# A change to a kernel

A Trainium2 kernel in Tile. Each change is traced through the code before it is run; then its result is given, and at the end why.

## The inputs

The reference program's inputs, by name, type and shape:

~~~text
x: float32 [3125, 256]
src: int32 [53125]
dst: int32 [53125]
edge_weight: float32 [53125]
L0_gnn_W0: float32 [128, 256]
L0_gnn_b0: float32 [128]
L0_gnn_W1: float32 [128, 128]
L0_gnn_b1: float32 [128]
L0_mix_wq: float32 [256, 256]
L0_mix_wk: float32 [256, 256]
L0_mix_wv: float32 [256, 256]
L0_mix_wo: float32 [256, 256]
L0_mix_bo: float32 [256]
L0_mix_ln_k_g: float32 [64]
L0_mix_ln_k_b: float32 [64]
L0_mix_ln_v_g: float32 [64]
L0_mix_ln_v_b: float32 [64]
L0_ffn_gate_w: float32 [256, 8]
L0_ffn_gate_b: float32 [8]
L0_ffn_w1: float32 [8, 256, 1024]
L0_ffn_b1: float32 [8, 1024]
L0_ffn_w2: float32 [8, 1024, 256]
L0_ffn_b2: float32 [8, 256]
~~~

## The kernel

This version passes the check below. Parts that the changes do not touch are left out, as marked.

~~~python
from contextlib import ExitStack
import concourse.bass as bass
import concourse.tile as tile
from concourse import mybir
from concourse.masks import make_identity
from concourse._compat import with_exitstack
FP = mybir.dt.float32
BF = mybir.dt.bfloat16
I32 = mybir.dt.int32
AF = mybir.ActivationFunctionType
ALU = mybir.AluOpType
AX = mybir.AxisListType
PSUM = bass.MemoryType.PSUM
P = 128
N = 3125
D = 256
HD = 128
NE = 53125
NT = 25
NP = NT * P
LAST = N - (NT - 1) * P
SW = 512
STRIPS = [(0, 4), (4, 4), (8, 4), (12, 4), (16, 4), (20, 3), (23, 2)]
EL = 125
EK = NE // EL
EW = 5
NWIN = EK // EW
DUMP = NP * NP
GR = 5
NG = N // GR
GC = 125
NC = NG // GC
SLOT = 128
CA = NP // P
GP = GR * CA
GB = 16
NEXP = 8
CAP = 489
CT = [(j * P, min(P, CAP - j * P)) for j in range((CAP + P - 1) // P)]
F = 1024
FC = F // P
XROWS = NEXP * CAP
FAR = 1 << 20
XW = 2 * D + 2
EPS = 1e-5
FMAX = 3.4028234663852886e38
def rows_all(ap, offset, n):
    return bass.AP(tensor=ap.tensor, offset=ap.offset + offset, ap=[[0, P], [1, n]])
@with_exitstack
def gps_layer(ctx: ExitStack, tc: tile.TileContext, a: dict, out: bass.AP):
    nc = tc.nc
    adj = nc.dram_tensor("adj", [NP * NP + EW * P, 1], FP, kind="Internal").ap()
    keys = nc.dram_tensor("keys", [NE], FP, kind="Internal").ap()
    xbuf = nc.dram_tensor("xbuf", [XROWS, XW], FP, kind="Internal").ap()
    adj_rows = adj[0 : NP * NP].rearrange("(c r) one -> c (r one)", r=NP)
    const = ctx.enter_context(tc.tile_pool(name="const", bufs=1))
    keep = ctx.enter_context(tc.tile_pool(name="keep", bufs=1))
    small = ctx.enter_context(tc.tile_pool(name="small", bufs=3))
    ps_acc = ctx.enter_context(tc.tile_pool(name="ps_acc", bufs=4, space=PSUM))
    ps_mm = ctx.enter_context(tc.tile_pool(name="ps_mm", bufs=2, space=PSUM))
    def acc():
        return ps_acc.tile([P, SW], FP, tag="acc", name="acc")
    mm_pools = [ps_mm]
    def mm():
        mm_pools.append(mm_pools.pop(0))
        return mm_pools[-1].tile([P, SW], FP, tag="mm", name="mm")
    ident = const.tile([P, P], FP)
    make_identity(nc, ident)
    eps_t = const.tile([P, 1], FP)
    nc.vector.memset(eps_t, EPS)
    xa = keep.tile([P, NT, D], FP, tag="xa", name="xa")
    xn = keep.tile([P, NT, D], FP, tag="xn", name="xn")
    def load_tiles(dst, src, t0, t1):
        full = min(t1, NT - 1)
        if full > t0:
            nc.scalar.dma_start(
                dst[:, t0:full, :], src[t0 * P : full * P, :].rearrange("(t p) d -> p t d", p=P)
            )
        if t1 == NT:
            nc.scalar.dma_start(dst[:LAST, NT - 1, :], src[(NT - 1) * P : N, :])
    def inv_sqrt(dst, var, nt):
        v = small.tile([P, 4], FP, tag="nv", name="nv")[:, :nt]
        h = small.tile([P, 4], I32, tag="nh", name="nh")[:, :nt]
        t = small.tile([P, 4], FP, tag="nt", name="nt")[:, :nt]
        nc.vector.tensor_scalar(v, var, EPS, None, op0=ALU.add)
        nc.vector.tensor_scalar(h, v.bitcast(I32), 1, None, op0=ALU.arith_shift_right)
        nc.vector.tensor_scalar(
            dst.bitcast(I32), h, -1.0, float(0x5F3759DF), op0=ALU.mult, op1=ALU.add
        )
        for _ in range(3):
            nc.vector.scalar_tensor_tensor(t, dst, -0.5, dst, op0=ALU.mult, op1=ALU.mult)
            nc.vector.tensor_tensor(t, t, v, ALU.mult)
            nc.vector.scalar_tensor_tensor(dst, t, 1.5, dst, op0=ALU.add, op1=ALU.mult)
    def layer_norm(dst, src, nt):
        mv = small.tile([P, 4, 2], FP, tag="mv", name="mv")
        for j in range(nt):
            st = small.tile([P, 6], FP, tag="st", name="st")
            nc.vector.bn_stats(st, src[:, j, :])
            nc.vector.bn_aggr(mv[:, j, :], st)
        rs = small.tile([P, 4], FP, tag="rs", name="rs")
        nc.scalar.activation(rs[:, :nt], mv[:, :nt, 1], AF.Sqrt, bias=eps_t, scale=1.0)
        nc.vector.reciprocal(rs[:, :nt], rs[:, :nt])
        for j in range(nt):
# ... lines 104 to 106 left out
            )
    def transposed(dst, src, nt):
        for d in range(2):
            pt = mm()
            for j in range(nt):
                nc.tensor.transpose(
                    pt[:, j * P : (j + 1) * P], src[:, j, d * P : (d + 1) * P], ident
                )
            nc.scalar.copy(dst[:, d, : nt * P], pt[:, : nt * P])
    def softmax(dst, src, nt, w):
        mx = small.tile([P, 4], FP, tag="mx", name="mx")
# ... lines 118 to 122 left out
        sm = small.tile([P, 4], FP, tag="sm", name="sm")
# ... lines 124 to 128 left out
    def general():
        with ExitStack() as ph:
            build = ph.enter_context(tc.tile_pool(name="g_build", bufs=1))
            wide = ph.enter_context(tc.tile_pool(name="g_wide", bufs=4))
            junk = ph.enter_context(tc.tile_pool(name="g_junk", bufs=2))
            win = ph.enter_context(tc.tile_pool(name="g_win", bufs=4))
            zero = build.tile([P, NP], FP)
            nc.vector.memset(zero, 0.0)
            def key_of(dst, t_src, t_dst):
                ri = build.tile([EL, EK], I32, tag="ri", name="ri")
                ci = build.tile([EL, EK], I32, tag="ci", name="ci")
                nc.sync.dma_start(ri, t_src)
                nc.sync.dma_start(ci, t_dst)
                rf = build.tile([EL, EK], FP, tag="rf", name="rf")
                cf = build.tile([EL, EK], FP, tag="cf", name="cf")
                nc.vector.tensor_copy(rf, ri)
                nc.vector.tensor_copy(cf, ci)
                nc.vector.scalar_tensor_tensor(
                    dst, cf, float(NP), rf, op0=ALU.mult, op1=ALU.add
                )
            key_f = build.tile([EL, EK], FP)
            key_of(key_f, a["src"], a["dst"])
            nc.sync.dma_start(keys.rearrange("(p k) -> p k", k=EK), key_f)
            key_c = build.tile([EL, EK], FP)
            key_of(key_c, a["src_c"], a["dst_c"])
            di = build.tile([EL, EK], I32)
# ... lines 155 to 158 left out
            to_dump = build.tile([EL, EK], FP)
            nc.vector.tensor_copy(to_dump, di)
            nc.vector.tensor_sub(to_dump, to_dump, key_c)
            ei = build.tile([EL, EW * EL], I32)
            nc.gpsimd.iota(ei, pattern=[[1, EW * EL]], base=0, channel_multiplier=-1)
            later = build.tile([EL, EW * EL], BF)
            nc.vector.tensor_scalar(later, ei, 0.0, None, op0=ALU.is_gt)
            sums = build.tile([EL, EK], FP)
            idx = build.tile([EL, EK], I32)
# ... lines 168 to 172 left out
            def window(w):
                kb = wide.tile([P, EW * EL], FP, tag="kb", name="kb")
                vb = wide.tile([P, EW * EL], FP, tag="vb", name="vb")
                nc.sync.dma_start(kb, rows_all(keys, w * EW * EL, EW * EL))
                nc.sync.dma_start(vb, rows_all(a["edge_weight"], w * EW * EL, EW * EL))
                seen = win.tile([EL, EW], FP, tag="seen", name="seen")
                for j in range(EW):
# ... lines 180 to 182 left out
                    jk = junk.tile([EL, EW * EL], FP, tag="jk", name="jk")
# ... lines 184 to 188 left out
                    jb = junk.tile([EL, EW * EL], BF, tag="jb", name="jb")
# ... lines 190 to 214 left out
    g_pool = att_scope.enter_context(tc.tile_pool(name="g_pool", bufs=1, side="right"))
    att = att_scope.enter_context(tc.tile_pool(name="att", bufs=1, side="right"))
    g = g_pool.tile([P, NT, HD], FP)
    xnT = att.tile([P, 2, NP], FP)
    w_kv = att.tile([P, 2, 2 * D], FP)
    w_q = att.tile([P, 2, D], FP)
    w_o = att.tile([P, 2, D], FP)
    ln_g = att.tile([P, 8, 64], FP)
    ln_b = att.tile([P, 8, 64], FP)
    b_o = att.tile([P, D], FP)
    kvT = att.tile([P, 2, P], FP)
    kvo = att.tile([P, 2, D], FP)
    w_mix = att.tile([P, 2, D], FP)
    with ExitStack() as ph:
        build = ph.enter_context(tc.tile_pool(name="build", bufs=1))
        early = ExitStack()
        find = early.enter_context(tc.tile_pool(name="find", bufs=1))
        prep = early.enter_context(tc.tile_pool(name="prep", bufs=NC))
        tab_i = find.tile([EL, EK + 1], I32)
        tab = find.tile([EL, EK + 2], FP)
# ... lines 235 to 240 left out
        fi = find.tile([P, 1], I32)
        nc.gpsimd.iota(fi, pattern=[[0, 1]], base=0, channel_multiplier=EK)
        ti = find.tile([P, NG], I32)
        nc.gpsimd.iota(ti, pattern=[[GR, NG]], base=0, channel_multiplier=0)
        gi = find.tile([P, NC], I32)
        nc.gpsimd.iota(gi, pattern=[[GR * GC, NC]], base=0, channel_multiplier=GR)
        si = find.tile([P, P], I32)
        nc.gpsimd.iota(si, pattern=[[1, P]], base=0, channel_multiplier=0)
        thr = find.tile([P, NG], FP)
        nc.vector.tensor_copy(thr, ti)
        g_thr = build.tile([P, NC], FP)
        nc.vector.tensor_copy(g_thr, gi)
        steps_f = build.tile([P, P], FP)
        nc.vector.tensor_copy(steps_f, si)
        ones_f = find.tile([P, EK], FP)
# ... lines 256 to 259 left out
        part = find.tile([EL, NG], FP)
# ... lines 261 to 264 left out
        start = find.tile([GC, NC], FP)
        lt = find.tile([GC, EK], FP)
        first = find.tile([GC, NC], FP)
# ... lines 268 to 277 left out
        some = find.tile([GC, NC], FP)
# ... lines 279 to 284 left out
        start_i = find.tile([GC, NC], I32)
# ... lines 286 to 289 left out
        weights = a["edge_weight"].rearrange("(e one) -> e one", one=1)
        edge = build.tile([P, 4, NG], FP)
        matched = find.tile([GC, NC], FP)
        runs = []
        for c in range(NC):
            q = prep.tile([GC, 4, SLOT], FP, tag="q", name="q")
            ends = prep.tile([GC, 2, SLOT], I32, tag="ends", name="ends")
# ... lines 297 to 311 left out
        for c, (q, ends) in enumerate(runs):
            cut = prep.tile([GC, 2, SLOT], I32, tag="cut", name="cut")
# ... lines 314 to 324 left out
            hit = prep.tile([GC, SLOT], FP, tag="hit", name="hit")
# ... lines 326 to 339 left out
        total = mm()
        nc.tensor.matmul(total[:1, :NC], ones_f[:GC, 0:1], matched, start=True, stop=True)
        found = find.tile([1, 1], FP)
        nc.vector.tensor_reduce(found, total[:1, :NC], AX.X, ALU.add)
        found_i = keep.tile([1, 1], I32, tag="found", name="found")
        nc.vector.tensor_copy(found_i, found)
        early.close()
        ps_b = ph.enter_context(tc.tile_pool(name="ps_b", bufs=2, space=PSUM))
        sel = ph.enter_context(tc.tile_pool(name="sel", bufs=3))
        stage = ph.enter_context(tc.tile_pool(name="stage", bufs=2))
        def batch(g0):
            ng = min(GB, NG - g0)
            row, blk, cell, val = (edge[:, i, g0 : g0 + ng, None] for i in range(4))
            in_row = sel.tile([P, GB, GR], FP, tag="in_row", name="in_row")[:, :ng]
# ... lines 354 to 358 left out
            in_blk = sel.tile([P, GB, CA], FP, tag="in_blk", name="in_blk")[:, :ng]
# ... lines 360 to 363 left out
            lhs = sel.tile([P, GB, GR, CA], FP, tag="lhs", name="lhs")[:, :ng]
            nc.vector.tensor_tensor(
                lhs, in_row[:, :, :, None].to_broadcast([P, ng, GR, CA]),
                in_blk[:, :, None, :].to_broadcast([P, ng, GR, CA]), ALU.mult,
            )
            rhs = sel.tile([P, GB, P], FP, tag="rhs", name="rhs")[:, :ng]
# ... lines 370 to 373 left out
            st = stage.tile([P, GB, P], FP, tag="st", name="st_rows")
            for j0 in range(0, ng, 4):
                nj = min(4, ng - j0)
                k = g0 // 4 + j0 // 4
                p = ps_b.tile([P, SW], FP, tag="b", name="b") if k % 3 == 2 else acc()
                for j in range(nj):
                    nc.tensor.matmul(
                        p[:GP, j * P : (j + 1) * P], lhs[:, j0 + j], rhs[:, j0 + j],
                        start=True, stop=True,
                    )
                nc.scalar.copy(
                    st[:GP, j0 : j0 + nj, :],
                    p[:GP, : nj * P].rearrange("p (g b) -> p g b", b=P),
                )
            rows = adj[g0 * GP * P : (g0 + ng) * GP * P, :].rearrange(
                "(g p b) one -> p g (b one)", p=GP, b=P
            )
            nc.sync.dma_start(rows[:112], st[:112, :ng, :])
            nc.sync.dma_start(rows[112:GP], st[112:GP, :ng, :])
        nc.scalar.dma_start(w_kv, a["wkv"].rearrange("(c p) n -> p c n", p=P))
        nc.scalar.dma_start(w_q, a["wq"].rearrange("(c p) n -> p c n", p=P))
        nc.scalar.dma_start(w_o, a["woT"].rearrange("(c p) n -> p c n", p=P))
        nc.scalar.dma_start(b_o, rows_all(a["bo"], 0, D))
        for i, (gain, bias) in enumerate((("ln_k_g", "ln_k_b"), ("ln_v_g", "ln_v_b"))):
            for dst, name in ((ln_g, gain), (ln_b, bias)):
                v = a[name]
                nc.scalar.dma_start(
                    dst[:, 4 * i : 4 * i + 4, :],
                    bass.AP(tensor=v.tensor, offset=v.offset, ap=[[0, P], [0, 4], [1, 64]]),
                )
        nc.vector.memset(kvT, 0.0)
        for w in range(0, NG, GB):
            batch(w)
    found_v = nc.values_load(found_i[0:1, 0:1], min_val=0, max_val=NE)
    with tc.If(found_v < NE):
        general()
    w0T = const.tile([P, 2, HD], FP)
    nc.sync.dma_start(w0T, a["w0T"].rearrange("(c p) n -> p c n", p=P))
    w1T = const.tile([P, HD], FP)
    nc.sync.dma_start(w1T, a["w1T"])
    b0 = const.tile([P, 1], FP)
    nc.sync.dma_start(b0, a["b0"].rearrange("(p one) -> p one", one=1))
    b1 = const.tile([P, HD], FP)
    nc.sync.dma_start(b1, rows_all(a["b1"], 0, HD))
    gate_w = const.tile([P, 2, NEXP], FP)
    nc.sync.dma_start(gate_w, a["gate_w"].rearrange("(c p) n -> p c n", p=P))
    gate_b = const.tile([P, NEXP], FP)
    nc.sync.dma_start(gate_b, rows_all(a["gate_b"], 0, NEXP))
    f_b1 = const.tile([P, NEXP, FC], FP)
    nc.sync.dma_start(f_b1, a["f_b1"].rearrange("p (e f) -> p e f", f=FC))
    ones = const.tile([P, P], FP)
    nc.vector.memset(ones, 1.0)
    gate_c = const.tile([P, 2, NEXP], FP)
    pm = mm()
    for d in range(2):
        nc.tensor.matmul(pm[:, :NEXP], ones, gate_w[:, d, :], start=(d == 0), stop=(d == 1))
    nc.vector.scalar_tensor_tensor(
        gate_c, pm[:, None, :NEXP].to_broadcast([P, 2, NEXP]), -1.0 / D, gate_w,
        op0=ALU.mult, op1=ALU.add,
    )
    ri = const.tile([P, P], I32)
    nc.gpsimd.iota(ri, pattern=[[1, P]], base=0, channel_multiplier=-1)
    upto = const.tile([P, P], FP)
    nc.vector.tensor_scalar(upto, ri, 0.0, None, op0=ALU.is_ge)
    pi = const.tile([P, NEXP], I32)
    nc.gpsimd.iota(pi, pattern=[[-1, NEXP]], base=NEXP, channel_multiplier=0)
    rev = const.tile([P, NEXP], FP)
    nc.vector.tensor_copy(rev, pi)
    qi = const.tile([1, NEXP], I32)
    nc.gpsimd.iota(qi, pattern=[[CAP, NEXP]], base=-1, channel_multiplier=0)
    run = const.tile([P, NEXP], FP)
    nc.vector.memset(run, 0.0)
    nc.vector.tensor_copy(run[:1, :], qi)
    tok = const.tile([P, NT], I32)
    nc.gpsimd.iota(tok, pattern=[[P, NT]], base=0, channel_multiplier=1)
    s_idx = const.tile([P, NT], I32)
    gnn = ctx.enter_context(ExitStack())
    hold = gnn.enter_context(tc.tile_pool(name="hold", bufs=1))
    apool = gnn.enter_context(tc.tile_pool(name="apool", bufs=4))
    zpool = gnn.enter_context(tc.tile_pool(name="zpool", bufs=2))
    kvp = att_scope.enter_context(tc.tile_pool(name="kvp", bufs=2, side="right"))
    hT = hold.tile([P, 2, NP], FP)
    nc.vector.memset(hT[:, :, N:], 0.0)
    empty = hold.tile([P, XW], FP)
    nc.vector.memset(empty, 0.0)
    nc.vector.memset(empty[:, 2 * D + 1 : 2 * D + 2].bitcast(I32), NP)
    n = NEXP * CAP // P
    nc.gpsimd.dma_start(
        xbuf[: n * P, :].rearrange("(p t) d -> p t d", p=P),
        empty[:, None, :].to_broadcast([P, n, XW]),
    )
    nc.gpsimd.dma_start(xbuf[n * P :, :], empty[: NEXP * CAP - n * P, :])
    CH = 5
    def spmm(s, stationary, n, between=lambda i: None):
        t0, nt = STRIPS[s]
        c0, w = t0 * P, min(nt * P, N - t0 * P)
        ps = [acc() for _ in range(n)]
        for q in range(NT // CH):
            at = apool.tile([P, CH, SW], FP, tag="at", name="at")
            r0, full = q * CH * P, min(CH, (N - q * CH * P) // P)
            nc.sync.dma_start(
                at[:, :full, :w],
                adj_rows[r0 : r0 + full * P, c0 : c0 + w].rearrange("(c p) r -> p c r", p=P),
            )
            if full < CH:
                nc.sync.dma_start(at[:LAST, full, :w], adj_rows[r0 + full * P : N, c0 : c0 + w])
            for i in range(CH):
                c = q * CH + i
                k = P if c < NT - 1 else LAST
                for d in range(n):
                    nc.tensor.matmul(
                        ps[d][:, :w], stationary(c, d)[:k], at[:k, i, :w],
                        start=(c == 0), stop=(c == NT - 1),
                    )
            between(s * (NT // CH) + q)
        return ps
    ps_kv = att_scope.enter_context(tc.tile_pool(name="ps_kv", bufs=1, space=PSUM))
    pk = [ps_kv.tile([P, P], FP, tag=f"kv{hp}", name=f"pk{hp}") for hp in range(2)]
    def kv_tile(t):
        pkv = mm()
        for d in range(2):
            nc.tensor.matmul(
                pkv, xnT[:, d, t * P : (t + 1) * P], w_kv[:, d, :],
                start=(d == 0), stop=(d == 1),
            )
        p3 = pkv.rearrange("p (h d) -> p h d", d=64)
        mean = small.tile([P, 8], FP, tag="kmean", name="kmean")
        nc.vector.tensor_reduce(mean, p3, AX.X, ALU.add)
        nc.vector.tensor_scalar_mul(mean, mean, 1.0 / 64.0)
        kv = kvp.tile([P, 8, 64], FP, tag="kv", name="kv")
# ... lines 504 to 506 left out
        sq = kvp.tile([P, 8, 64], FP, tag="sq", name="sq")
        nc.scalar.activation(sq, kv, AF.Square, scale=0.125)
        rs = small.tile([P, 8], FP, tag="krs", name="krs")
        nc.vector.tensor_reduce(rs, sq, AX.X, ALU.add)
        nc.scalar.activation(rs, rs, AF.Sqrt, bias=eps_t, scale=1.0)
# ... lines 512 to 516 left out
        for hp in range(2):
# ... lines 518 to 520 left out
            )
    def mix_weights():
        for hp in range(2):
            for s in range(2):
# ... lines 525 to 530 left out
        for i in range(2):
# ... lines 532 to 537 left out
            nc.vector.tensor_copy(w_mix[:, i, :], p[:, :D])
    def mix_tiles(t0, nt):
        p = mm()
        for j in range(nt):
# ... lines 542 to 556 left out
    steps += [lambda t=t: mix_tiles(t, min(2, NT - t)) for t in range(0, NT, 2)]
    def beside(i):
        if i < len(steps) and steps[i]:
            steps[i]()
    for s, (t0, nt) in enumerate(STRIPS):
        c0, w = t0 * P, min(nt * P, N - t0 * P)
        ps = spmm(s, lambda c, d: xn[:, c, d * P : (d + 1) * P], 2, beside)
        nc.vector.tensor_copy(hT[:, 0, c0 : c0 + w], ps[0][:, :w])
        nc.scalar.copy(hT[:, 1, c0 : c0 + w], ps[1][:, :w])
        pg = mm()
        for j in range(nt):
            for d in range(2):
                nc.tensor.matmul(
                    pg[:, j * HD : (j + 1) * HD],
                    hT[:, d, c0 + j * P : c0 + (j + 1) * P], w0T[:, d, :],
                    start=(d == 0), stop=(d == 1),
                )
        nc.vector.tensor_copy(
            g[:, t0 : t0 + nt, :], pg[:, : nt * HD].rearrange("p (t d) -> p t d", d=HD)
        )
    late = keep.tile([P, NT, D], FP, tag="xn", name="late")
    s0, h_hi = late[:, :, :HD], late[:, :, HD:]
    def padded(p, t0, nt, func, **how):
        w = min(nt * P, N - t0 * P)
        zT = zpool.tile([P, SW], FP, tag="zT", name="zT")
        if w < nt * P:
            nc.vector.memset(zT[:, w : nt * P], 0.0)
        nc.scalar.activation(zT[:, :w], p[:, :w], func, **how)
        return zT
    for s, (t0, nt) in enumerate(STRIPS):
        (p,) = spmm(s, lambda c, d: g[:, c, :], 1, lambda i: beside(i + len(STRIPS) * NT // CH))
        zT = padded(p, t0, nt, AF.Identity, bias=b0, scale=1.0)
        pz = mm()
        for j in range(nt):
            nc.tensor.transpose(
                pz[:, j * P : (j + 1) * P], zT[:, j * P : (j + 1) * P], ident
            )
        softmax(
            s0[:, t0 : t0 + nt, :], pz[:, : nt * P].rearrange("p (t d) -> p t d", d=HD), nt, HD
        )
        lo = zpool.tile([P, 4, HD], FP, tag="lo", name="lo")
        for j in range(0, nt, 2):
            m = min(2, nt - j)
            t = t0 + j
            pt = mm()
            for i in range(m):
                for d in range(2):
                    nc.tensor.transpose(
                        pt[:, i * D + d * P : i * D + (d + 1) * P],
                        hT[:, d, (t + i) * P : (t + i + 1) * P], ident,
                    )
            h3 = pt[:, : m * D].rearrange("p (t d) -> p t d", d=D)
            nc.scalar.copy(h_hi[:, t : t + m, :], h3[:, :, HD:])
            nc.vector.tensor_tensor(
                lo[:, j : j + m, :], h3[:, :, :HD], s0[:, t : t + m, :], ALU.add
            )
        nc.scalar.activation(lo[:, :nt, :], lo[:, :nt, :], AF.Tanh)
        x = xa[:, t0 : t0 + nt, :HD]
        nc.vector.tensor_tensor(x, x, lo[:, :nt, :], ALU.add)
    att_scope.close()
    mm_pools.append(ctx.enter_context(tc.tile_pool(name="ps_m2", bufs=2, space=PSUM)))
    wts = ctx.enter_context(tc.tile_pool(name="wts", bufs=2, side="right"))
    def expert_weights(e):
        w1 = wts.tile([P, 2, F], FP, tag="w1", name="w1")
        nc.scalar.dma_start(w1, a["f_w1"][e].rearrange("(c p) f -> p c f", p=P))
        w2 = wts.tile([P, FC, D], FP, tag="w2", name="w2")
        nc.scalar.dma_start(w2, a["f_w2"][e].rearrange("(c p) d -> p c d", p=P))
        b2 = wts.tile([P, D], FP, tag="b2", name="b2")
        nc.scalar.dma_start(b2, rows_all(a["f_b2"], e * D, D))
        return w1, w2, b2
    ahead = [expert_weights(e) for e in range(2)]
    strip = gnn.enter_context(tc.tile_pool(name="strip", bufs=2))
    rpool = gnn.enter_context(tc.tile_pool(name="rpool", bufs=3))
    for s, (t0, nt) in enumerate(STRIPS):
        tiles = slice(t0, t0 + nt)
        def st(tag):
            return small.tile([P, 4, NEXP], FP, tag=tag, name=tag)[:, :nt, :]
        def st1(tag):
            return small.tile([P, 4], FP, tag=tag, name=tag)[:, :nt]
        def wide_(v):
            return v[:, :, None].to_broadcast([P, nt, NEXP])
        rows = rpool.tile([P, 4, XW], FP, tag="rows", name="rows")[:, :nt, :]
        x = rows[:, :, D : 2 * D]
        nc.scalar.copy(x[:, :, :HD], xa[:, tiles, :HD])
        nc.gpsimd.tensor_copy(rows[:, :, 2 * D + 1].bitcast(I32), tok[:, tiles])
        stats = small.tile([P, 4, 2, 6], FP, tag="stats", name="stats")
        for j in range(nt):
            nc.vector.bn_stats(stats[:, j, 0, :], x[:, j, :HD])
        (p,) = spmm(s, lambda c, d: s0[:, c, :], 1)
        zT = padded(p, t0, nt, AF.Copy)
        pz = mm()
        for j in range(nt):
            nc.tensor.matmul(
                pz[:, j * HD : (j + 1) * HD], zT[:, j * P : (j + 1) * P], w1T,
                start=True, stop=True,
            )
        s1 = strip.tile([P, 4, HD], FP, tag="s1", name="s1")[:, :nt, :]
        nc.vector.tensor_tensor(
            s1, pz[:, : nt * HD].rearrange("p (t d) -> p t d", d=HD),
            b1[:, None, :].to_broadcast([P, nt, HD]), ALU.add,
        )
        mx = st1("mx1")
        nc.vector.tensor_reduce(mx, s1, AX.X, ALU.max, negate=True)
        sm = st1("sm1")
        for j in range(nt):
            nc.scalar.activation(
                s1[:, j, :], s1[:, j, :], AF.Exp, bias=mx[:, j : j + 1], scale=1.0,
                accum_out=sm[:, j : j + 1],
            )
        nc.vector.reciprocal(sm, sm)
        for j in range(nt):
            nc.vector.scalar_tensor_tensor(
                s1[:, j, :], s1[:, j, :], sm[:, j : j + 1], h_hi[:, t0 + j, :],
                op0=ALU.mult, op1=ALU.add,
            )
        nc.scalar.activation(s1, s1, AF.Tanh)
        nc.vector.tensor_tensor(x[:, :, HD:], xa[:, tiles, HD:], s1, ALU.add)
        xT = strip.tile([P, 2, SW], FP, tag="xT", name="xT")
        transposed(xT, x, nt)
        pg = mm()
        for j in range(nt):
            for d in range(2):
                nc.tensor.matmul(
                    pg[:, j * NEXP : (j + 1) * NEXP], xT[:, d, j * P : (j + 1) * P],
                    gate_c[:, d, :], start=(d == 0), stop=(d == 1),
                )
        mv = small.tile([P, 4, 2], FP, tag="mv", name="mv")[:, :nt, :]
        for j in range(nt):
            nc.vector.bn_stats(stats[:, j, 1, :], x[:, j, HD:])
            nc.vector.bn_aggr(mv[:, j, :], stats[:, j, :, :])
        rs = st1("rs2")
        inv_sqrt(rs, mv[:, :, 1], nt)
        logit = st("logit")
        nc.vector.tensor_tensor(
            logit, pg[:, : nt * NEXP].rearrange("p (t e) -> p t e", e=NEXP), wide_(rs), ALU.mult
        )
        nc.vector.tensor_tensor(
            logit, logit, gate_b[:, None, :].to_broadcast([P, nt, NEXP]), ALU.add
        )
        top = st1("top")
        nc.vector.tensor_reduce(top, logit, AX.X, ALU.max)
        oh = st("oh")
        nc.vector.tensor_tensor(oh, logit, wide_(top), ALU.is_ge)
        nc.vector.tensor_tensor(oh, oh, rev[:, None, :].to_broadcast([P, nt, NEXP]), ALU.mult)
        first = st1("first")
        nc.vector.tensor_reduce(first, oh, AX.X, ALU.max)
        nc.vector.tensor_tensor(oh, oh, wide_(first), ALU.is_equal)
        pp = mm()[:, : nt * NEXP]
        p3 = pp.rearrange("p (t e) -> p t e", e=NEXP)
        nc.tensor.matmul(
            pp, ones, run[:, None, :].to_broadcast([P, nt, NEXP]), start=True, stop=False
        )
        for j in range(nt - 1):
            nc.tensor.matmul(
                p3[:, j + 1 :, :], ones,
                oh[:, j : j + 1, :].to_broadcast([P, nt - 1 - j, NEXP]), start=False, stop=False,
            )
        nc.tensor.matmul(pp, upto, oh, start=False, stop=True)
        nmr = st1("nmr")
        nc.vector.scalar_tensor_tensor(
            nmr, mv[:, :, 0], -1.0, rs, op0=ALU.mult, op1=ALU.mult
        )
        for j in range(nt):
            nc.scalar.activation(
                rows[:, j, :D], x[:, j, :], AF.Identity, bias=nmr[:, j : j + 1],
                scale=rs[:, j : j + 1],
            )
        nc.vector.tensor_tensor(logit, logit, wide_(top), ALU.subtract)
        nc.scalar.activation(logit, logit, AF.Exp)
        end = st1("end")
        nc.vector.tensor_scalar(
            end, first, -float(CAP), float((NEXP + 1) * CAP), op0=ALU.mult, op1=ALU.add
        )
        took = st("took")
        nc.vector.tensor_tensor(took, oh, p3, ALU.mult)
        row = st1("row")
        nc.vector.tensor_reduce(row, took, AX.X, ALU.add)
        nc.vector.tensor_tensor(end, row, end, ALU.is_ge)
        nc.vector.scalar_tensor_tensor(
            s_idx[:, tiles], end, float(FAR), row, op0=ALU.mult, op1=ALU.add
        )
        sm = st1("sm2")
        nc.vector.tensor_reduce(sm, logit, AX.X, ALU.add)
        nc.vector.reciprocal(rows[:, :, 2 * D], sm)
        for j in range(nt):
            nc.vector.tensor_tensor(run, run, oh[:, j, :], ALU.add)
        for j in range(nt):
            t = t0 + j
            n = P if t < NT - 1 else LAST
            sc = nc.gpsimd.indirect_dma_start(
                out=xbuf,
                out_offset=bass.IndirectOffsetOnAxis(ap=s_idx[:n, t : t + 1], axis=0),
                in_=rows[:n, j, :],
                in_offset=None,
                bounds_check=XROWS - 1,
                oob_is_err=False,
            )
            tc.declare_no_dep(sc.ins, group="slots", reason="tokens have rows of their own")
            tc.add_to_no_dep_group("slots", sc.ins)
        full = min(nt, NT - 1 - t0)
        nc.sync.dma_start(
            out[t0 * P : (t0 + full) * P, :].rearrange("(t p) d -> p t d", p=P), x[:, :full, :]
        )
        if full < nt:
            nc.sync.dma_start(out[(t0 + full) * P : N, :], x[:LAST, full, :])
    gnn.close()
    with ExitStack() as ph:
        ffn = ph.enter_context(tc.tile_pool(name="ffn", bufs=2))
        fin = ph.enter_context(tc.tile_pool(name="fin", bufs=3))
        fc1 = ph.enter_context(tc.tile_pool(name="fc1", bufs=1))
        lim = fc1.tile([P, 3], FP)
        nc.vector.memset(lim[:, 0:1], 1e4)
        nc.vector.memset(lim[:, 1:2], -1e4)
        nc.vector.memset(lim[:, 2:3], 0.0)
        for e in range(NEXP):
            w1, w2, b2 = ahead[e] if e < 2 else expert_weights(e)
            r0, r1 = e * CAP, (e + 1) * CAP
            rw = r0 + CT[-1][0]
            xe = ffn.tile([P, 4, XW], FP, tag="xe", name="xe")
            nc.sync.dma_start(xe[:, :3, :], xbuf[r0:rw, :].rearrange("(t p) d -> p t d", p=P))
            nc.sync.dma_start(xe[: CT[-1][1], 3, :], xbuf[rw:r1, :])
            xeT = ffn.tile([P, 2, CAP], FP, tag="xeT", name="xeT")
            for d in range(2):
                pt = mm()
                for j, (c0, n) in enumerate(CT):
                    nc.tensor.transpose(
                        pt[:, c0 : c0 + n], xe[:n, j, d * P : (d + 1) * P], ident[:n, :n]
                    )
                nc.scalar.copy(xeT[:, d, :], pt[:, :CAP])
            hm = ffn.tile([P, FC, CAP], FP, tag="hm", name="hm")
            for f in range(FC):
                p = acc()
                for d in range(2):
                    nc.tensor.matmul(
                        p[:, :CAP], w1[:, d, f * P : (f + 1) * P], xeT[:, d, :],
                        start=(d == 0), stop=(d == 1),
                    )
                nc.scalar.activation(
                    hm[:, f, :], p[:, :CAP], AF.Relu, bias=f_b1[:, e, f : f + 1], scale=1.0
                )
            for j, (c0, n) in enumerate(CT):
                p = mm()
                for f in range(FC):
                    nc.tensor.matmul(
                        p[:n, :D], hm[:, f, c0 : c0 + n], w2[:, f, :],
                        start=(f == 0), stop=(f == FC - 1),
                    )
                y = fin.tile([P, D], FP, tag="y", name="y")[:n]
                nc.vector.tensor_tensor(y, p[:n, :D], b2[:n], ALU.add)
                nc.scalar.activation(y, y, AF.Copy, scale=xe[:n, j, 2 * D : 2 * D + 1])
                for i in range(3):
                    mk = fin.tile([P, D], I32, tag="mk", name="mk")[:n]
                    if i == 0:
                        nc.vector.tensor_scalar(mk, y, FMAX, None, op0=ALU.is_gt)
                    elif i == 1:
                        nc.vector.tensor_scalar(mk, y, -FMAX, None, op0=ALU.is_lt)
                    else:
                        nc.vector.tensor_tensor(mk, y, y, ALU.not_equal)
                    nc.vector.copy_predicated(y, mk, lim[:n, i : i + 1].to_broadcast([n, D]))
                nc.vector.tensor_tensor(y, y, xe[:n, j, D : 2 * D], ALU.add)
                sc = nc.gpsimd.indirect_dma_start(
                    out=out,
                    out_offset=bass.IndirectOffsetOnAxis(
                        ap=xe[:n, j, 2 * D + 1 : 2 * D + 2].bitcast(I32), axis=0
                    ),
                    in_=y,
                    in_offset=None,
                    bounds_check=N - 1,
                    oob_is_err=False,
                )
                tc.declare_no_dep(sc.ins, group="out", reason="tokens have rows of their own")
                tc.add_to_no_dep_group("out", sc.ins)
def kernel(**inputs):
    import numpy as np
    import concourse.bacc as bacc
    from concourse.bass_utils import run_bass_kernel_spmd
    v = {k: np.asarray(x) for k, x in inputs.items()}
    by_column = lambda x: x.reshape(EK, EL).T
    laid = {
        "x": v["x"],
        "src": v["src"].reshape(EL, EK),
        "dst": v["dst"].reshape(EL, EK),
        "src_c": by_column(v["src"]),
        "dst_c": by_column(v["dst"]),
        "edge_weight": v["edge_weight"],
        "w0T": v["L0_gnn_W0"].T,
        "b0": v["L0_gnn_b0"],
        "w1T": v["L0_gnn_W1"].T,
        "b1": v["L0_gnn_b1"],
        "wq": v["L0_mix_wq"],
        "wkv": np.concatenate([v["L0_mix_wk"].T, v["L0_mix_wv"].T], axis=1),
        "woT": v["L0_mix_wo"].T,
        "bo": v["L0_mix_bo"],
        "ln_k_g": v["L0_mix_ln_k_g"],
        "ln_k_b": v["L0_mix_ln_k_b"],
        "ln_v_g": v["L0_mix_ln_v_g"],
        "ln_v_b": v["L0_mix_ln_v_b"],
        "gate_w": v["L0_ffn_gate_w"],
        "gate_b": v["L0_ffn_gate_b"],
        "f_w1": v["L0_ffn_w1"],
        "f_b1": v["L0_ffn_b1"].reshape(NEXP, FC, P).transpose(2, 0, 1).reshape(P, NEXP * FC),
        "f_w2": v["L0_ffn_w2"],
        "f_b2": v["L0_ffn_b2"].reshape(NEXP * D),
    }
    nc = bacc.Bacc("TRN2", target_bir_lowering=False, num_devices=1)
    arrays, args = {}, {}
    for name, x in laid.items():
        x = np.ascontiguousarray(x)
        arrays[f"in_{name}"] = x
        args[name] = nc.dram_tensor(
            f"in_{name}", x.shape, mybir.dt.from_np(x.dtype), kind="ExternalInput"
        ).ap()
    out = nc.dram_tensor("out_0", (N, D), FP, kind="ExternalOutput").ap()
    with tile.TileContext(nc) as tc:
        gps_layer(tc, args, out)
    r = run_bass_kernel_spmd(nc, [arrays], core_ids=[0])
    return r.results[0]["out_0"]
~~~

## The check

Each version is built for the chip and then run in the instruction-level simulator with its race detector on. The run must end, and the outputs must be finite and agree with the reference within bounds. A version can fail by a data race, a semaphore race, a deadlock, NaN or inf, wrong values, a read of memory that it has not written, or a refusal by the build. The simulator fills memory that was never written with NaN and refuses most reads of bytes that still belong to an earlier tile. Tile gives a tile its slot at its first write; tiles of one tag take their slots in the order in which the code first writes them, while other ready work may be reordered; a deadlock over slots is found when the kernel is built.

## Change 1, to the kernel above

~~~diff
--- before.py
+++ after.py
@@ -36,7 +36,8 @@
 GB = 16
 NEXP = 8
 CAP = 489
-CT = [(j * P, min(P, CAP - j * P)) for j in range((CAP + P - 1) // P)]
+HALF = 2 * P
+BIG = 4
 F = 1024
 FC = F // P
 XROWS = NEXP * CAP
@@ -419,8 +420,6 @@
     nc.sync.dma_start(gate_w, a["gate_w"].rearrange("(c p) n -> p c n", p=P))
     gate_b = const.tile([P, NEXP], FP)
     nc.sync.dma_start(gate_b, rows_all(a["gate_b"], 0, NEXP))
-    f_b1 = const.tile([P, NEXP, FC], FP)
-    nc.sync.dma_start(f_b1, a["f_b1"].rearrange("p (e f) -> p e f", f=FC))
     ones = const.tile([P, P], FP)
     nc.vector.memset(ones, 1.0)
     gate_c = const.tile([P, 2, NEXP], FP)
@@ -447,6 +446,12 @@
     tok = const.tile([P, NT], I32)
     nc.gpsimd.iota(tok, pattern=[[P, NT]], base=0, channel_multiplier=1)
     s_idx = const.tile([P, NT], I32)
+    ki = const.tile([1, NEXP], I32)
+    nc.gpsimd.iota(
+        ki, pattern=[[-8 * CAP - 1, NEXP]], base=8 + NEXP - 1, channel_multiplier=0
+    )
+    key_base = const.tile([1, NEXP], FP)
+    nc.vector.tensor_copy(key_base, ki)
     gnn = ctx.enter_context(ExitStack())
     hold = gnn.enter_context(tc.tile_pool(name="hold", bufs=1))
     apool = gnn.enter_context(tc.tile_pool(name="apool", bufs=4))
@@ -615,16 +620,23 @@
         nc.vector.tensor_tensor(x, x, lo[:, :nt, :], ALU.add)
     att_scope.close()
     mm_pools.append(ctx.enter_context(tc.tile_pool(name="ps_m2", bufs=2, space=PSUM)))
-    wts = ctx.enter_context(tc.tile_pool(name="wts", bufs=2, side="right"))
-    def expert_weights(e):
+    wts_0 = ctx.enter_context(tc.tile_pool(name="wts_0", bufs=1, side="right"))
+    f_w1 = a["f_w1"].rearrange("e (c p) f -> p e c f", p=P)
+    f_w2 = a["f_w2"].rearrange("e (c p) d -> p e c d", p=P)
+    f_b2 = a["f_b2"].rearrange("(e d) -> e d", d=D)
+    f_b1 = a["f_b1"].rearrange("p (e f) -> p e f", f=FC)
+    def expert_weights(wts, e):
+        one = bass.ds(e, 1)
         w1 = wts.tile([P, 2, F], FP, tag="w1", name="w1")
-        nc.scalar.dma_start(w1, a["f_w1"][e].rearrange("(c p) f -> p c f", p=P))
+        nc.scalar.dma_start(w1[:, None], f_w1[:, one])
         w2 = wts.tile([P, FC, D], FP, tag="w2", name="w2")
-        nc.scalar.dma_start(w2, a["f_w2"][e].rearrange("(c p) d -> p c d", p=P))
-        b2 = wts.tile([P, D], FP, tag="b2", name="b2")
-        nc.scalar.dma_start(b2, rows_all(a["f_b2"], e * D, D))
-        return w1, w2, b2
-    ahead = [expert_weights(e) for e in range(2)]
+        nc.scalar.dma_start(w2[:, None], f_w2[:, one])
+        b1_e = wts.tile([P, FC], FP, tag="b1_e", name="b1_e")
+        nc.scalar.dma_start(b1_e[:, None], f_b1[:, one])
+        b2_e = wts.tile([P, D], FP, tag="b2_e", name="b2_e")
+        nc.scalar.dma_start(b2_e[:, None], f_b2[one, :].partition_broadcast(P))
+        return w1, w2, b1_e, b2_e
+    ahead = expert_weights(wts_0, 0)
     strip = gnn.enter_context(tc.tile_pool(name="strip", bufs=2))
     rpool = gnn.enter_context(tc.tile_pool(name="rpool", bufs=3))
     for s, (t0, nt) in enumerate(STRIPS):
@@ -635,34 +647,34 @@
             return small.tile([P, 4], FP, tag=tag, name=tag)[:, :nt]
         def wide_(v):
             return v[:, :, None].to_broadcast([P, nt, NEXP])
+        stats = small.tile([P, 4, 2, 6], FP, tag="stats", name="stats")
+        for j in range(nt):
+            nc.vector.bn_stats(stats[:, j, 0, :], xa[:, t0 + j, :HD])
+        (p,) = spmm(s, lambda c, d: s0[:, c, :], 1)
+        zT = padded(p, t0, nt, AF.Copy)
+        pz = mm()
+        for j in range(nt):
+            nc.tensor.matmul(
+                pz[:, j * HD : (j + 1) * HD], zT[:, j * P : (j + 1) * P], w1T,
+                start=True, stop=True,
+            )
+        s1 = strip.tile([P, 4, HD], FP, tag="s1", name="s1")[:, :nt, :]
+        nc.vector.tensor_tensor(
+            s1, pz[:, : nt * HD].rearrange("p (t d) -> p t d", d=HD),
+            b1[:, None, :].to_broadcast([P, nt, HD]), ALU.add,
+        )
+        mx = st1("mx1")
+        nc.vector.tensor_reduce(mx, s1, AX.X, ALU.max, negate=True)
+        sm = st1("sm1")
+        for j in range(nt):
+            nc.scalar.activation(
+                s1[:, j, :], s1[:, j, :], AF.Exp, bias=mx[:, j : j + 1], scale=1.0,
+                accum_out=sm[:, j : j + 1],
+            )
         rows = rpool.tile([P, 4, XW], FP, tag="rows", name="rows")[:, :nt, :]
         x = rows[:, :, D : 2 * D]
         nc.scalar.copy(x[:, :, :HD], xa[:, tiles, :HD])
         nc.gpsimd.tensor_copy(rows[:, :, 2 * D + 1].bitcast(I32), tok[:, tiles])
-        stats = small.tile([P, 4, 2, 6], FP, tag="stats", name="stats")
-        for j in range(nt):
-            nc.vector.bn_stats(stats[:, j, 0, :], x[:, j, :HD])
-        (p,) = spmm(s, lambda c, d: s0[:, c, :], 1)
-        zT = padded(p, t0, nt, AF.Copy)
-        pz = mm()
-        for j in range(nt):
-            nc.tensor.matmul(
-                pz[:, j * HD : (j + 1) * HD], zT[:, j * P : (j + 1) * P], w1T,
-                start=True, stop=True,
-            )
-        s1 = strip.tile([P, 4, HD], FP, tag="s1", name="s1")[:, :nt, :]
-        nc.vector.tensor_tensor(
-            s1, pz[:, : nt * HD].rearrange("p (t d) -> p t d", d=HD),
-            b1[:, None, :].to_broadcast([P, nt, HD]), ALU.add,
-        )
-        mx = st1("mx1")
-        nc.vector.tensor_reduce(mx, s1, AX.X, ALU.max, negate=True)
-        sm = st1("sm1")
-        for j in range(nt):
-            nc.scalar.activation(
-                s1[:, j, :], s1[:, j, :], AF.Exp, bias=mx[:, j : j + 1], scale=1.0,
-                accum_out=sm[:, j : j + 1],
-            )
         nc.vector.reciprocal(sm, sm)
         for j in range(nt):
             nc.vector.scalar_tensor_tensor(
@@ -761,48 +773,79 @@
             nc.sync.dma_start(out[(t0 + full) * P : N, :], x[:LAST, full, :])
     gnn.close()
     with ExitStack() as ph:
-        ffn = ph.enter_context(tc.tile_pool(name="ffn", bufs=2))
+        wts = ph.enter_context(tc.tile_pool(name="wts", bufs=3))
+        ffn = ph.enter_context(tc.tile_pool(name="ffn", bufs=3))
         fin = ph.enter_context(tc.tile_pool(name="fin", bufs=3))
         fc1 = ph.enter_context(tc.tile_pool(name="fc1", bufs=1))
         lim = fc1.tile([P, 3], FP)
         nc.vector.memset(lim[:, 0:1], 1e4)
         nc.vector.memset(lim[:, 1:2], -1e4)
         nc.vector.memset(lim[:, 2:3], 0.0)
-        for e in range(NEXP):
-            w1, w2, b2 = ahead[e] if e < 2 else expert_weights(e)
-            r0, r1 = e * CAP, (e + 1) * CAP
-            rw = r0 + CT[-1][0]
-            xe = ffn.tile([P, 4, XW], FP, tag="xe", name="xe")
-            nc.sync.dma_start(xe[:, :3, :], xbuf[r0:rw, :].rearrange("(t p) d -> p t d", p=P))
-            nc.sync.dma_start(xe[: CT[-1][1], 3, :], xbuf[rw:r1, :])
-            xeT = ffn.tile([P, 2, CAP], FP, tag="xeT", name="xeT")
+        total = mm()
+        nc.tensor.matmul(total[:, :NEXP], ones, run, start=True, stop=True)
+        order = fc1.tile([1, NEXP], FP)
+        nc.vector.scalar_tensor_tensor(
+            order, total[:1, :NEXP], 8.0, key_base, op0=ALU.mult, op1=ALU.add
+        )
+        nc.vector.max(order, order)
+        key_i = fc1.tile([1, NEXP], I32)
+        nc.vector.tensor_copy(key_i, order)
+        id_i = fc1.tile([1, NEXP], I32)
+        nc.vector.tensor_scalar(id_i, key_i, NEXP - 1, None, op0=ALU.bitwise_and)
+        nc.vector.tensor_scalar(id_i, id_i, -1.0, float(NEXP - 1), op0=ALU.mult, op1=ALU.add)
+        few = fc1.tile([1, 1], I32)
+        nc.vector.tensor_scalar(
+            few, key_i[:, BIG : BIG + 1], float(8 * HALF + 8), None, op0=ALU.is_lt
+        )
+        def tokens(row, slots):
+            xe = ffn.tile([P, 2, XW], FP, tag="xe", name="xe")
+            n = slots // P
+            nc.sync.dma_start(
+                xe[:, :n, :], xbuf[bass.ds(row, n * P), :].rearrange("(t p) d -> p t d", p=P)
+            )
+            if n * P < slots:
+                nc.sync.dma_start(
+                    xe[: slots - n * P, n, :], xbuf[bass.ds(row + n * P, slots - n * P), :]
+                )
+            return xe
+        def turned(xe, slots):
+            tiles = [(c, min(P, slots - c)) for c in range(0, slots, P)]
+            xeT = ffn.tile([P, 2, HALF], FP, tag="xeT", name="xeT")
+            pt = mm()
             for d in range(2):
-                pt = mm()
-                for j, (c0, n) in enumerate(CT):
+                for j, (c, n) in enumerate(tiles):
                     nc.tensor.transpose(
-                        pt[:, c0 : c0 + n], xe[:n, j, d * P : (d + 1) * P], ident[:n, :n]
+                        pt[:, d * HALF + c : d * HALF + c + n],
+                        xe[:n, j, d * P : (d + 1) * P], ident[:n, :n],
                     )
-                nc.scalar.copy(xeT[:, d, :], pt[:, :CAP])
-            hm = ffn.tile([P, FC, CAP], FP, tag="hm", name="hm")
+            nc.scalar.copy(
+                xeT[:, :, :slots], pt.rearrange("p (d s) -> p d s", d=2)[:, :, :slots]
+            )
+            return xeT
+        def inner(xeT, w1, b1_e, slots):
+            hm = ffn.tile([P, FC, HALF], FP, tag="hm", name="hm")
             for f in range(FC):
                 p = acc()
                 for d in range(2):
                     nc.tensor.matmul(
-                        p[:, :CAP], w1[:, d, f * P : (f + 1) * P], xeT[:, d, :],
+                        p[:, :slots], w1[:, d, f * P : (f + 1) * P], xeT[:, d, :slots],
                         start=(d == 0), stop=(d == 1),
                     )
                 nc.scalar.activation(
-                    hm[:, f, :], p[:, :CAP], AF.Relu, bias=f_b1[:, e, f : f + 1], scale=1.0
-                )
-            for j, (c0, n) in enumerate(CT):
+                    hm[:, f, :slots], p[:, :slots], AF.Relu, bias=b1_e[:, f : f + 1], scale=1.0
+                )
+            return hm
+        def outer(hm, xe, w2, b2_e, slots):
+            for j, c in enumerate(range(0, slots, P)):
+                n = min(P, slots - c)
                 p = mm()
                 for f in range(FC):
                     nc.tensor.matmul(
-                        p[:n, :D], hm[:, f, c0 : c0 + n], w2[:, f, :],
+                        p[:n, :D], hm[:, f, c : c + n], w2[:, f, :],
                         start=(f == 0), stop=(f == FC - 1),
                     )
                 y = fin.tile([P, D], FP, tag="y", name="y")[:n]
-                nc.vector.tensor_tensor(y, p[:n, :D], b2[:n], ALU.add)
+                nc.vector.tensor_tensor(y, p[:n, :D], b2_e[:n], ALU.add)
                 nc.scalar.activation(y, y, AF.Copy, scale=xe[:n, j, 2 * D : 2 * D + 1])
                 for i in range(3):
                     mk = fin.tile([P, D], I32, tag="mk", name="mk")[:n]
@@ -826,6 +869,43 @@
                 )
                 tc.declare_no_dep(sc.ins, group="out", reason="tokens have rows of their own")
                 tc.add_to_no_dep_group("out", sc.ins)
+        def work(halves):
+            held = []
+            for weights, xe, slots in halves:
+                w1, w2, b1_e, b2_e = weights
+                xeT = turned(xe, slots)
+                if held:
+                    outer(*held)
+                held = [inner(xeT, w1, b1_e, slots), xe, w2, b2_e, slots]
+            outer(*held)
+        gate = tokens(0, HALF)
+        row_i = fc1.tile([1, NEXP], I32)
+        behind = fc1.tile([1, NEXP], FP)
+        nc.vector.tensor_scalar(
+            behind, gate[:1, 0, :NEXP], 0.0, 0.0, op0=ALU.is_lt, op1=ALU.mult
+        )
+        nc.vector.scalar_tensor_tensor(
+            behind, id_i, float(CAP), behind, op0=ALU.mult, op1=ALU.add
+        )
+        nc.vector.tensor_scalar(row_i, behind, float(HALF), None, op0=ALU.add)
+        def second(r):
+            e = nc.scalar.value_load(id_i[0:1, r : r + 1], min_val=0, max_val=NEXP - 1)
+            row = nc.sync.value_load(
+                row_i[0:1, r : r + 1], min_val=HALF, max_val=HALF + (NEXP - 1) * CAP
+            )
+            return expert_weights(wts, e), tokens(row, CAP - HALF), CAP - HALF
+        few_v = nc.values_load(few[0:1, 0:1], min_val=0, max_val=1)
+        with tc.If(few_v < 1):
+            work(second(r) for r in range(BIG, NEXP))
+        def halves():
+            for e in range(NEXP):
+                yield (
+                    expert_weights(wts, e) if e else ahead,
+                    gate if e == 0 else tokens(e * CAP, HALF), HALF,
+                )
+            for r in range(BIG):
+                yield second(r)
+        work(halves())
 def kernel(**inputs):
     import numpy as np
     import concourse.bacc as bacc
~~~

### Trace

1. Hunks in order.
- `CT` goes; `HALF = 256`, `BIG = 4` arrive.
- The const tile `f_b1` goes; the name becomes a DRAM view.
- New `ki`, `key_base` [1, 8] in `const`.
- `wts` (bufs 2) becomes `wts_0` (bufs 1); `expert_weights` slices with `bass.ds(e, 1)` and adds tags `b1_e`, `b2_e`; `ahead` is expert 0 only.
- Strip loop: `bn_stats` reads `xa`; the `rows` block moves below the Exp loop.
- FFN: `wts`, `ffn` at bufs 3; `total` (tag mm), `order`, `key_i`, `id_i`, `few`; helpers `tokens`, `turned`, `inner`, `outer`.
- `work`, `gate`, `behind`, `row_i`, `second`, a `tc.If`, `halves`.

2. Strip loop. The old `x[:, j, :HD]` was a copy of `xa[:, t0 + j, :HD]`, so the statistics match. `xa` is last written in the previous loop. The first reader of `x` is `transposed(xT, x, nt)`, after both halves are written. `rows` still exists before `rows[:, j, :D]` is written. Closed.

3. Key arithmetic. `run` row 0 starts at `e * CAP - 1` and gains `oh`. `ones` sums the partitions, so `total[e] = 489e - 1 + cnt_e`. `ki[e] = 15 - 3913e`. Then `order = 8 * total + ki = 8 * cnt_e + 7 - e`. For e = 7: 27384 - 8 + 15 - 27391 + 8cnt = 8cnt. The low three bits are `7 - e`, and `id_i = 7 - (key & 7) = e`. Keys are distinct and at most 25607, exact in fp32.

4. Do the padding rows of tile 24 spoil `run`? `LAST` = 53, so 75 rows are padding, and `run` adds `oh` on all 128 partitions. They only arrive at the last tile, after all real tokens. A count can therefore only be too high, which keeps the later test conservative. `is_equal` yields 0 or 1, so `run` stays finite. `run` is final before `total` reads it.

5. `nc.vector.max(order, order)`. The result is used as eight values in descending order. The Trainium skill, "VectorE: DVE Perf Modes", describes Max8 as eight comparators, one per slice; the skill does not say whether in-place use is accepted or what the order is. Input and output are the same eight elements exactly. This stays open as a build risk. `bitwise_and` is int32 to int32 with an integer immediate, alone in its instruction; the existing `arith_shift_right` has that form.

6. `few`. The threshold is 8 * 256 + 8 = 2056, so `few = 1` when the rank 4 count is at most 256. Then ranks 4 to 7 have no token beyond slot 255, and `for r in range(BIG)` covers ranks 0 to 3. When `few = 0` the `If` handles ranks 4 to 7. Every expert's first half is always run. With 3200 counted rows the mean is 400, so either branch is possible, and both cover all tokens.

7. Second-half rows. `row = 489e + 256`, slots = 233, `n` = 1. The loads are rows `row..row+127` and `xe[:105, 1]` from `row+128..row+232`. For e = 7: row = 3679, last row 3911 = `XROWS - 1`. The `max_val` is 256 + 3423 = 3679. In bounds. Unfilled slots hold zeros and the index `NP`, which `bounds_check=N - 1` drops.

8. `turned`. For 256 slots `pt` columns 0..511 are all written. For 233 slots, d = 0 writes 0..127 and 128..232, d = 1 writes 256..488. The copy reads `[:, :, :233]` of each half, exactly those. `inner` reads `xeT[:, d, :slots]`; `outer` reads `hm[:, f, 128:233]` and `xe[:105, 1]`. All written. Each `outer` group has its own mm tile, and each `inner` group its own acc tile.

9. Are the dynamic reads of `xbuf` ordered after the scatters? `gate = tokens(0, HALF)` reads `xbuf` statically, after every scatter with `out=xbuf`. `behind = (gate < 0) * 0.0` is zero for any value, NaN included, because the comparison comes first. `row_i` depends on `behind`, the `value_load` on `row_i`, and the DMA on that register. The chain closes the order. `e` is loaded on the scalar engine and used by `nc.scalar.dma_start`; `row` is loaded on sync and used by `nc.sync.dma_start`.

10. Slots of tag `xe` inside the `If`. `gate` is written before the block and last read after it, so it holds one of three slots throughout. Two remain. `work` runs `second(4)`, `turned`, `inner`; then `second(5)` takes the last slot, `turned`, `outer(4)`, `inner(5)`; then `second(6)` needs a slot, and `xe` of rank 4 is freed by `outer(4)`, written earlier in program order. Two slots suffice. `wts` has three slots with two live; `hm` of rank 4 is read by `outer(4)` before `inner(5)`. `total` is released once `order` is written, before the block. No cycle.

11. Slots after the block. Expert 0 uses `gate` and `ahead`. Expert 1 loads `xe` and `wts` tiles, then `outer(0)` frees `gate`. At expert 4, experts 3 and 4 are live and a third slot allows prefetch. At the last trip `second(3)` is followed by the final `outer(*held)`. The sync queue carries only `xe` loads and `row` loads; `row_i` needs only `gate` and `id_i`. Scalar carries weight DMAs that wait on slots freed by older `outer` calls, whose activations precede them in program order.

12. SBUF per partition in the FFN phase. A weight set is 8192 + 8192 + 32 + 1024 = 17440 bytes; four sets give about 68 KiB. `ffn`: `xe` 4112, `xeT` 2048, `hm` 8192, times three, about 42 KiB. `fin` is 6 KiB, `keep` 50 KiB, `const` under 5 KiB. The total is near 172 KiB of about 208. PSUM stays 4 + 2 + 2 = 8 banks.

13. Writes to `out`. The scatters belong to group "out" and each token has one slot, so the rows are disjoint across halves and across the block. The no-dependency declaration covers only that group, so the scatters still follow the strip stores. Calls now span the `If` boundary; the printed lines show no conflict there.

14. Weight DMAs. `w1[:, None]` is [128, 1, 2, 1024] against `f_w1[:, one]`, matching. `b1_e[:, None]` is [128, 1, 8], and `b2_e[:, None]` is [128, 1, 256] against the broadcast row. No cast or transpose is asked of the scalar queue. The left-out lines touch none of these names as far as printed.

15. Weighing. No fault follows from the printed lines. The remaining risks lie in the build: in-place `max`, register-offset DMAs with rearranged or broadcast sources, and `gate` living across the `If`. The riskiest new access is `xbuf[bass.ds(row, n * P), :]`, ordered by `behind, gate[:1, 0, :NEXP]` and bounded by `max_val=HALF + (NEXP - 1) * CAP`. The forecast is a pass.

Verdict before the run: it passes the check (chance of passing: 69 in 100).

### Result

The version deadlocked.

~~~text
DeadlockException: Deadlock detected!
Tile xe_8481 (needed by I-8454, BassTileConditionalBlock from kernel.py::898) is waiting for a slot of tag 'xe' (without tag= or offset=, a tile's tag is its name) of pool 'ffn' (bufs=3); only 1 of that tag's slots is held (by xe_8433), but this control-flow block can't start until as many are free as its body uses.
If the tiles on a line above must be live at the same time, raise bufs= for their tag or give some of them another tag.
  line 950, in kernel: with tile.TileContext(nc) as tc:
~~~

## Trying a fix

The message says that the block at line 898 waits on tag 'xe' of pool 'ffn' (bufs=3), with one slot held by xe_8433. By the message, this block can't start until as many slots of tag `xe` are free as its body uses. `work(second(r) for r in range(BIG, NEXP))` writes four `xe` tiles, one per rank 4 to 7, so it uses all three slots. `gate = tokens(0, HALF)` holds one: it is written before the `If`, and `halves()` reads it afterwards for expert 0. The release needs the block finished, and the block needs the release. Step 10 counted two live tiles inside instead. `gate` must not occupy a slot of that tag. At bufs=4 the four body tiles would use all four; five would cost two more tiles. `ahead` and the `fc1` tiles already have slots of their own.

~~~diff
--- before.py
+++ after.py
@@ -798,6 +798,6 @@
             few, key_i[:, BIG : BIG + 1], float(8 * HALF + 8), None, op0=ALU.is_lt
         )
-        def tokens(row, slots):
-            xe = ffn.tile([P, 2, XW], FP, tag="xe", name="xe")
+        def tokens(row, slots, pool=ffn):
+            xe = pool.tile([P, 2, XW], FP, tag="xe", name="xe")
             n = slots // P
             nc.sync.dma_start(
@@ -879,5 +879,5 @@
                 held = [inner(xeT, w1, b1_e, slots), xe, w2, b2_e, slots]
             outer(*held)
-        gate = tokens(0, HALF)
+        gate = tokens(0, HALF, fc1)
         row_i = fc1.tile([1, NEXP], I32)
         behind = fc1.tile([1, NEXP], FP)
~~~

With `gate` in pool `fc1`, all three `xe` slots of `ffn` are free when the block starts, and no tile of `wts`, `fin`, `mm` or `acc` is live across it. The new slot costs 4112 bytes per partition, which brings about 172 KiB to about 176 of 208. The static read of `xbuf` and the chain through `behind` stay as they were. The risk left is a fault hidden until now, in the in-place `max` or the register-offset loads. Chance of passing: 80 in 100.

The patched version passed the check.

The pass confirms that freeing the third `xe` slot of `ffn` removes the deadlock, and bounds the other risks only for this check, on no chip. The patch cures the fault for the check: it adds no order and keeps every part of the change, for 4112 bytes per partition. That bufs=4 would still fail and five would do was not run. The printed lines show no other tile that needs the same move.

## Why change 1 failed

The rule that decides the case comes from the message: for a tag none of whose earlier tiles the body uses, a control-flow block can't start until as many slots are free as its body uses, so a tile of that tag that is written before the block and whose release needs the block finished must have a slot beside those. Before the change no `xe` tile was live across an `If`: the expert loop was straight-line code, in which each new tile could wait for an older one's last reader.

On a chip. The build stops while the instructions are being ordered, so no program exists and nothing reaches a chip.

The trace in hindsight. Step 10 reached the place and closed it wrongly. Its count of two live `xe` tiles inside `work` is right. The unchecked assumption was that a `tc.If` body takes and frees slots one at a time against the tiles outside it, as straight-line code does.

The printed code showed both halves: `second(r) for r in range(BIG, NEXP)` against `bufs=3`, and `gate if e == 0` handing `gate` to readers after the block. `ahead` also lives across the block, but in its own pool `wts_0`. Step 15 listed "`gate` living across the `If`" as a risk, yet forecast a pass. Its claim that no fault follows from the printed lines rested on step 10 and was false. The in-place `max` of step 5 stands unchanged in the patched version.

To carry over. When a change adds a `tc.If`, list for each pool tag used in its body the tiles written before the block and read after it. Compare `bufs` minus those tiles with the slots the body cycles through, not with its peak of live tiles.
